# Software-pipelining the slot computation in `scatter_rows` on the Vector engine

A Trainium2 kernel in raw Bass, reviewed for correctness before it was run.

## The reference

~~~python
import numpy as np
import jax
import jax.numpy as jnp
def _softmax(x, axis=-1):
    return jax.nn.softmax(x, axis=axis)
def _gelu(x):
    return jax.nn.gelu(x, approximate=True)
def _silu(x):
    return jax.nn.silu(x)
def _sigmoid(x):
    return jax.nn.sigmoid(x)
def _layernorm(x, axis=-1, eps=1e-05):
    m = jnp.mean(x, axis=axis, keepdims=True)
    v = jnp.var(x, axis=axis, keepdims=True)
    return (x - m) / jnp.sqrt(v + eps)
def _scatter_add(tgt, idx, src, axis=0):
    return tgt.at[idx].add(src)
def _segment_sum(src, seg, n):
    return jax.ops.segment_sum(src, seg, n)
kernel_name = 'mk_gnn_resnorm_d4_gnn_r16_f038f3'
def setup_inputs(seed: int=0):
    np.random.seed(seed)
    _w = jnp.asarray
    def _rec_inputs():
        import jax
        import jax.numpy as jnp
        _gk = jax.random.key(seed)
        x = 0.4998 + 0.2888 * jax.random.normal(jax.random.fold_in(_gk, 1), (6250, 32), jnp.float32)
        src = jax.random.randint(jax.random.fold_in(_gk, 2), (200000,), 0, 6250, jnp.int32)
        dst = jnp.minimum((6250 * jax.random.uniform(jax.random.fold_in(_gk, 3), (200000,)) ** 2.0).astype(jnp.int32), 99999)
        _o = jnp.argsort(dst, stable=True)
        src = src[_o]
        dst = dst[_o]
        edge_attr_32 = -0.00010739 + 0.99994 * jax.random.normal(jax.random.fold_in(_gk, 12), (200000, 32), jnp.float32)
        edge_weight = jax.random.uniform(jax.random.fold_in(_gk, 14), (200000,), jnp.float32, 0.0, 1)
        return (x, src, dst, edge_attr_32, edge_weight)
    x, src, dst, edge_attr_32, edge_weight = _rec_inputs()
    def _L0_gnn_setup():
        import jax, jax.numpy as jnp
        import numpy as np
        NUM_LAYERS = 3
        ALPHA = 0.9
        N_NODES = 6250
        N_CLASSES = 32
        N_EDGES = 200000
        def _gcn_norm(edge_index, edge_weight, num_nodes):
            row, col = (edge_index[0], edge_index[1])
            deg = jax.ops.segment_sum(edge_weight, col, num_segments=num_nodes)
            deg_inv_sqrt = jnp.where(deg > 0, jax.lax.rsqrt(jnp.maximum(deg, 1e-38)), 0.0)
            return deg_inv_sqrt[row] * edge_weight * deg_inv_sqrt[col]
        key = jax.random.key(seed)
        k1, k2, k3 = jax.random.split(key, 3)
        y = jax.random.uniform(k1, (N_NODES, N_CLASSES), dtype=jnp.float32)
        edge_index = jax.random.randint(k2, (2, N_EDGES), 0, N_NODES, dtype=jnp.int64)
        edge_weight = jax.random.uniform(k3, (N_EDGES,), dtype=jnp.float32)
        return {'y': y, 'edge_index': edge_index, 'edge_weight': edge_weight}
    _L0_gnn_all = _L0_gnn_setup()
    _L0_gnn_in = {k: v for k, v in _L0_gnn_all.items() if k in ()}
    del _L0_gnn_all
    def _L1_gnn_setup():
        import jax, jax.numpy as jnp
        import numpy as np
        N_NODES = 6250
        N_EDGES = 25000
        D = 32
        EH = 128
        STEPS = 6
        def _gru_cell(x, h, wih, whh, bih, bhh):
            gi = x @ wih.T + bih
            gh = h @ whh.T + bhh
            ir, iz, inn = jnp.split(gi, 3, axis=-1)
            hr, hz, hn = jnp.split(gh, 3, axis=-1)
            r = jax.nn.sigmoid(ir + hr)
            z = jax.nn.sigmoid(iz + hz)
            n = jnp.tanh(inn + r * hn)
            return (1.0 - z) * n + z * h
        key = jax.random.key(seed)
        ks = jax.random.split(key, 12)
        s = 0.05
        return {'n_feat': jax.random.normal(ks[0], (N_NODES, D), jnp.float32), 'e_feat': jax.random.normal(ks[1], (N_EDGES, D), jnp.float32), 'src': jax.random.randint(ks[2], (N_EDGES,), 0, N_NODES, jnp.int32), 'dst': jax.random.randint(ks[3], (N_EDGES,), 0, N_NODES, jnp.int32), 'lin0_w': jax.random.normal(ks[4], (D, D), jnp.float32) * s, 'lin0_b': jnp.zeros((D,), jnp.float32), 'en1_w': jax.random.normal(ks[5], (EH, D), jnp.float32) * s, 'en1_b': jnp.zeros((EH,), jnp.float32), 'en2_w': jax.random.normal(ks[6], (D * D, EH), jnp.float32) * s, 'en2_b': jnp.zeros((D * D,), jnp.float32), 'conv_bias': jnp.zeros((D,), jnp.float32), 'gru_wih': jax.random.normal(ks[7], (3 * D, D), jnp.float32) * s, 'gru_whh': jax.random.normal(ks[8], (3 * D, D), jnp.float32) * s, 'gru_bih': jnp.zeros((3 * D,), jnp.float32), 'gru_bhh': jnp.zeros((3 * D,), jnp.float32)}
    _L1_gnn_all = _L1_gnn_setup()
    _L1_gnn_in = {k: v for k, v in _L1_gnn_all.items() if k in ('lin0_w', 'lin0_b', 'en1_w', 'en1_b', 'en2_w', 'en2_b', 'conv_bias', 'gru_wih', 'gru_whh', 'gru_bih', 'gru_bhh')}
    del _L1_gnn_all
    def _L2_gnn_setup():
        import jax, jax.numpy as jnp
        import numpy as np
        N_NODES = 6250
        key = jax.random.key(seed)
        k1, k2, k3, k4 = jax.random.split(key, 4)
        features = jax.random.normal(k1, (N_NODES, 32), dtype=jnp.float32)
        src = jax.random.randint(k2, (100000,), 0, N_NODES, dtype=jnp.int64)
        dst = jax.random.randint(k3, (100000,), 0, N_NODES, dtype=jnp.int64)
        weight = jax.random.normal(k4, (32, 32), dtype=jnp.float32) * (1.0 / np.sqrt(32.0))
        bias = jnp.zeros((32,), dtype=jnp.float32)
        return {'features': features, 'src': src, 'dst': dst, 'weight': weight, 'bias': bias}
    _L2_gnn_all = _L2_gnn_setup()
    _L2_gnn_in = {k: v for k, v in _L2_gnn_all.items() if k in ('weight', 'bias')}
    del _L2_gnn_all
    def _L3_gnn_setup():
        import jax, jax.numpy as jnp
        import numpy as np
        key = jax.random.key(seed)
        k1, k2 = jax.random.split(key)
        N, E, F = (6250, 100000, 32)
        edge_index = jax.random.randint(k1, (2, E), 0, N, dtype=jnp.int64)
        input_feature = jax.random.normal(k2, (N, F), dtype=jnp.float32)
        return {'edge_index': edge_index, 'input_feature': input_feature}
    _L3_gnn_all = _L3_gnn_setup()
    _L3_gnn_in = {k: v for k, v in _L3_gnn_all.items() if k in ()}
    del _L3_gnn_all
    return {'x': x, 'src': src, 'dst': dst, 'edge_attr_32': edge_attr_32, 'edge_weight': edge_weight, 'L1_gnn_lin0_w': _L1_gnn_in['lin0_w'], 'L1_gnn_lin0_b': _L1_gnn_in['lin0_b'], 'L1_gnn_en1_w': _L1_gnn_in['en1_w'], 'L1_gnn_en1_b': _L1_gnn_in['en1_b'], 'L1_gnn_en2_w': _L1_gnn_in['en2_w'], 'L1_gnn_en2_b': _L1_gnn_in['en2_b'], 'L1_gnn_conv_bias': _L1_gnn_in['conv_bias'], 'L1_gnn_gru_wih': _L1_gnn_in['gru_wih'], 'L1_gnn_gru_whh': _L1_gnn_in['gru_whh'], 'L1_gnn_gru_bih': _L1_gnn_in['gru_bih'], 'L1_gnn_gru_bhh': _L1_gnn_in['gru_bhh'], 'L2_gnn_weight': _L2_gnn_in['weight'], 'L2_gnn_bias': _L2_gnn_in['bias']}
def reference(x, src, dst, edge_attr_32, edge_weight, L1_gnn_lin0_w, L1_gnn_lin0_b, L1_gnn_en1_w, L1_gnn_en1_b, L1_gnn_en2_w, L1_gnn_en2_b, L1_gnn_conv_bias, L1_gnn_gru_wih, L1_gnn_gru_whh, L1_gnn_gru_bih, L1_gnn_gru_bhh, L2_gnn_weight, L2_gnn_bias):
    import jax
    import jax.numpy as jnp
    def _L0_gnn_ref(y, edge_index, edge_weight):
        import jax, jax.numpy as jnp
        import numpy as np
        NUM_LAYERS = 3
        ALPHA = 0.9
        N_NODES = 6250
        N_CLASSES = 32
        N_EDGES = 200000
        def _gcn_norm(edge_index, edge_weight, num_nodes):
            row, col = (edge_index[0], edge_index[1])
            deg = jax.ops.segment_sum(edge_weight, col, num_segments=num_nodes)
            deg_inv_sqrt = jnp.where(deg > 0, jax.lax.rsqrt(jnp.maximum(deg, 1e-38)), 0.0)
            return deg_inv_sqrt[row] * edge_weight * deg_inv_sqrt[col]
        num_nodes = y.shape[0]
        row, col = (edge_index[0], edge_index[1])
        norm = _gcn_norm(edge_index, edge_weight, num_nodes)
        res = (1.0 - ALPHA) * y
        out = y
        for _ in range(NUM_LAYERS):
            msg = norm[:, None] * out[row]
            agg = jax.ops.segment_sum(msg, col, num_segments=num_nodes)
            out = jnp.clip(agg * ALPHA + res, 0.0, 1.0)
        return out
    def _L1_gnn_ref(n_feat, e_feat, src, dst, lin0_w, lin0_b, en1_w, en1_b, en2_w, en2_b, conv_bias, gru_wih, gru_whh, gru_bih, gru_bhh):
        import jax, jax.numpy as jnp
        import numpy as np
        N_NODES = 6250
        N_EDGES = 25000
        D = 32
        EH = 128
        STEPS = 6
        def _gru_cell(x, h, wih, whh, bih, bhh):
            gi = x @ wih.T + bih
            gh = h @ whh.T + bhh
            ir, iz, inn = jnp.split(gi, 3, axis=-1)
            hr, hz, hn = jnp.split(gh, 3, axis=-1)
            r = jax.nn.sigmoid(ir + hr)
            z = jax.nn.sigmoid(iz + hz)
            n = jnp.tanh(inn + r * hn)
            return (1.0 - z) * n + z * h
        n_nodes = n_feat.shape[0]
        out = jax.nn.relu(n_feat @ lin0_w.T + lin0_b)
        h = out
        eh = jax.nn.relu(e_feat @ en1_w.T + en1_b)
        w_e = (eh @ en2_w.T + en2_b).reshape(-1, D, D)
        for _ in range(STEPS):
            msg = jnp.einsum('ei,eio->eo', out[src], w_e)
            agg = jax.ops.segment_sum(msg, dst, num_segments=n_nodes) + conv_bias
            m = jax.nn.relu(agg)
            h = _gru_cell(m, h, gru_wih, gru_whh, gru_bih, gru_bhh)
            out = h
        return out
    def _L2_gnn_ref(features, src, dst, weight, bias):
        import jax, jax.numpy as jnp
        import numpy as np
        N_NODES = 6250
        n = features.shape[0]
        ones = jnp.ones(src.shape[0], dtype=features.dtype)
        deg_out = jax.ops.segment_sum(ones, src, num_segments=n)
        deg_in = jax.ops.segment_sum(ones, dst, num_segments=n)
        norm_src = jax.lax.rsqrt(jnp.maximum(deg_out, 1.0))
        norm_dst = jax.lax.rsqrt(jnp.maximum(deg_in, 1.0))
        h = features * norm_src[:, None]
        msgs = h[src]
        agg = jax.ops.segment_sum(msgs, dst, num_segments=n)
        agg = agg * norm_dst[:, None]
        out = agg @ weight + bias
        return jax.nn.relu(out)
    def _L3_gnn_ref(edge_index, input_feature):
        import jax, jax.numpy as jnp
        import numpy as np
        N = input_feature.shape[0]
        row, col = (edge_index[0], edge_index[1])
        w = jnp.where(row != col, 1.0, 0.0).astype(input_feature.dtype)
        loop = jnp.arange(N, dtype=row.dtype)
        row_f = jnp.concatenate([row, loop])
        col_f = jnp.concatenate([col, loop])
        w_f = jnp.concatenate([w, jnp.ones((N,), dtype=input_feature.dtype)])
        deg = jax.ops.segment_sum(w_f, col_f, num_segments=N)
        dis = jnp.where(deg > 0, jax.lax.rsqrt(deg), 0.0)
        ew = dis[row_f] * w_f * dis[col_f]
        out = jax.ops.segment_sum(ew[:, None] * input_feature[row_f], col_f, num_segments=N)
        return out
    edge_index = jnp.stack([src, dst])
    x = _layernorm(x + _L0_gnn_ref(x, edge_index, edge_weight), axis=-1)
    x = _layernorm(x + _L1_gnn_ref(x, edge_attr_32, src, dst, L1_gnn_lin0_w, L1_gnn_lin0_b, L1_gnn_en1_w, L1_gnn_en1_b, L1_gnn_en2_w, L1_gnn_en2_b, L1_gnn_conv_bias, L1_gnn_gru_wih, L1_gnn_gru_whh, L1_gnn_gru_bih, L1_gnn_gru_bhh), axis=-1)
    x = _layernorm(x + _L2_gnn_ref(x, src, dst, L2_gnn_weight, L2_gnn_bias), axis=-1)
    x = _layernorm(x + _L3_gnn_ref(edge_index, x), axis=-1)
    return x
_drawn_inputs = setup_inputs
def setup_inputs(seed=0):
    import zlib
    import numpy as np
    out = dict(_drawn_inputs(seed))
    spreads = {'L1_gnn_lin0_b': (0.0, 0.1),
     'L1_gnn_en1_b': (0.0, 0.1),
     'L1_gnn_en2_b': (0.0, 0.1),
     'L1_gnn_conv_bias': (0.0, 0.1),
     'L1_gnn_gru_bih': (0.0, 0.1),
     'L1_gnn_gru_bhh': (0.0, 0.1),
     'L2_gnn_bias': (0.0, 0.1)}
    factors = {}
    for name, (base, spread) in spreads.items():
        noise = np.random.default_rng([zlib.crc32(name.encode()), seed]).standard_normal(out[name].shape)
        drawn = base * np.exp(spread * noise) if base else spread * noise
        out[name] = jnp.asarray(drawn.astype(out[name].dtype))
    for name, factor in factors.items():
        out[name] = (out[name] * factor).astype(out[name].dtype)
    return out
~~~

## The kernel before

This version passed the check below.

Parts that the change does not touch are left out, as marked.

~~~python
from contextlib import ExitStack, contextmanager
import concourse.bass as bass
from concourse import mybir
from concourse.alu_op_type import AluOpType as ALU
F32 = mybir.dt.float32
BF16 = mybir.dt.bfloat16
F16 = mybir.dt.float16
I32 = mybir.dt.int32
U32 = mybir.dt.uint32
ACT = mybir.ActivationFunctionType
AX = mybir.AxisListType.X
P = 128
NODES, D, EDGES, K = 6250, 32, 200000, 128
EQ, ET = 125, 1600
NQ, NM = 98, 64
WN = 16
NC = NM // WN
HI, LO = 25, 16
NW = HI * LO
TC, L, BODIES = 8, 4, 62
TP = L * TC * BODIES
OQ, OC = 124, 16
GATE = 4 * D
META = 5
ROW = META + D
STEPS0, STEPS1, ALPHA, EPS = 3, 6, 0.9, 1e-5
ST, SBODIES = 16, 50
HT, HBODIES = 40, 20
FULL = NODES // NM
REST = NODES - FULL * NM
assert EQ * ET == EDGES and TP >= EDGES // P + NW and OQ * OC == TP and NW >= NQ * NC
@contextmanager
def phase(nc, *names):
    with ExitStack() as ctx:
        sems = [ctx.enter_context(nc.semaphore(n)) for n in names]
# ... lines 36 to 40 left out
        nc.all_engine_barrier()
class Chain:
    def __init__(self, eng, sem, base=0):
        self.eng, self.sem, self.base, self.n = eng, sem, base, 0
    def __call__(self, ins):
        self.n += 1
        ins.then_inc(self.sem, 1)
        self.eng.wait_ge(self.sem, self.base + self.n)
def peeled(eng, count, ahead=1):
    yield from range(ahead)
    with eng.Fori(ahead, count) as i:
        yield i
def is_first(i):
    return isinstance(i, int) and i == 0
def wait_after_first(eng, sem, value):
    if not is_first(value):
        eng.wait_ge(sem, value)
def hold(eng, sem):
    eng.sem_inc(sem, 1)
class Mem:
    pass
# ... lines 62 to 65 left out
def prepare_edges(nc, m, src, dst, weight):
    with phase(nc, "edges_in", "prep", "iotas") as (block, edges_in, prep, iotas):
# ... lines 68 to 78 left out
        def _(dve):
            do = Chain(dve, prep)
            do(nc.vector.memset(m.zeros[:, :], 0.0))
            V = nc.vector
# ... lines 83 to 85 left out
            do(V.tensor_copy(m.pcol[:, :], m.pcol_i[:, :]))
            do(V.tensor_scalar(m.ident[:, :], m.iota[:, 0:P], m.pcol[:, 0:1], None, ALU.is_equal))
            do(V.tensor_tensor(m.fold[:, :], m.ident[:, 0:D], m.ident[:, D:2 * D], ALU.add))
            do(V.tensor_tensor(m.fold[:, :], m.fold[:, :], m.ident[:, 2 * D:3 * D], ALU.add))
            do(V.tensor_tensor(m.fold[:, :], m.fold[:, :], m.ident[:, 3 * D:4 * D], ALU.add))
            do(V.tensor_scalar(m.earlier[:, :], m.iota[:, 0:P], m.pcol[:, 0:1], None, ALU.is_gt))
            do(V.tensor_scalar(m.others[:, :], m.iota[:, 0:P], m.pcol[:, 0:1], None, ALU.is_le))
            do(V.memset(m.ones_b[:, :], 1.0))
            do(V.memset(m.ones_f[:, :], 1.0))
            do(V.memset(m.zero_b[:, :], 0.0))
            do(V.tensor_scalar_add(m.node1[:, :], m.iota[:, 0:WN], 1.0))
            dve.wait_ge(edges_in, 48)
            meta_i = m.meta.bitcast(I32).rearrange("q (t r) -> q t r", r=META)
            meta_f = m.meta.rearrange("q (t r) -> q t r", r=META)
            do(V.tensor_copy(meta_i[:, :, 0], m.src[:, :]))
            do(V.tensor_scalar(m.tmp_i[:, :], m.dst[:, :], WN - 1, None, ALU.bitwise_and))
            do(V.tensor_scalar_add(meta_f[:, :, 1], m.tmp_i[:, :], 1.0))
            do(V.tensor_copy(meta_f[:, :, 2], m.wcol[:, :]))
            do(V.tensor_tensor(meta_f[:, :, 3], m.src[:, :], m.dst[:, :], ALU.not_equal))
            do(V.memset(meta_f[:, :, 4], 1.0))
            for out, x, shift, mask in ((m.win, m.dst, 4, 0xffff), (m.whi, m.dst, 8, 0xffff), (m.wlo, m.dst, 4, 15),
                                        (m.shi, m.src, 6, 0xffff), (m.slo, m.src, 0, 63)):
                do(V.tensor_scalar(m.tmp_i[:, :], x[:, :], shift, mask, ALU.logical_shift_right, ALU.bitwise_and))
                do(V.tensor_copy(out[:, :], m.tmp_i[:, :]))
def onehots(nc, out, digit, iota, n, w):
    return nc.vector.tensor_tensor(out, digit.unsqueeze(2).broadcast_to([EQ, n, w]),
                                   iota[0:EQ, 0:w].unsqueeze(1).broadcast_to([EQ, n, w]), ALU.is_equal)
def count_windows(nc, m):
    with phase(nc, "hots", "counted", "stored", "filled") as (block, hots, counted, stored, filled):
        @block.vector
        def _(dve):
            with dve.Fori(0, HBODIES) as i:
                for h in range(2):
                    dve.wait_ge(counted, i * 2 + h + 1)
                    c = bass.ds(i * 2 * HT + h * HT, HT)
                    onehots(nc, m.hot_hi[h], m.whi[:, c], m.iota, HT, HI).then_inc(hots, 1)
                    onehots(nc, m.hot_lo[h], m.wlo[:, c], m.iota, HT, LO).then_inc(hots, 1)
# ... lines 123 to 131 left out
                    for t in range(HT):
                        mm = nc.tensor.matmul(m.ps_count, m.hot_hi[h][:, t, :], m.hot_lo[h][:, t, :],
                                              start=False, stop=False, skip_group_check=True)
                    mm.then_inc(counted, 1)
            nc.tensor.matmul(m.ps_count, m.zero_b[0:1, 0:HI], m.zero_b[0:1, 0:LO], start=False, stop=True,
                             skip_group_check=True).then_inc(counted, 1)
        @block.sync
        def _(sp):
            for c in range(OC):
                sp.dma_start(m.slots.rearrange("(s t) r -> s (t r)", t=TP)[:, c * OQ * ROW:(c + 1) * OQ * ROW],
                             m.zeros[:, 0:OQ * ROW]).then_inc(filled, 16)
            sp.wait_ge(hots, 4 * HBODIES + 1)
            sp.dma_start(m.row_dram.rearrange("(h l) -> h l", l=LO), m.count[:, :]).then_inc(stored, 16)
            sp.wait_ge(stored, 16)
            sp.dma_start(m.cnt[:, :], m.row_dram.unsqueeze(0).broadcast_to([P, NW])).then_inc(stored, 16)
            sp.wait_ge(stored, 32)
            sp.wait_ge(filled, 16 * OC)
def place_windows(nc, m):
    with phase(nc, "placed") as (block, placed):
        @block.vector
        def _(dve):
            do = Chain(dve, placed)
            V = nc.vector
            do(V.tensor_scalar_add(m.cnt[:, :], m.cnt[:, :], float(P - 1)))
            do(V.tensor_copy(m.cnt_i[:, :], m.cnt[:, :]))
            do(V.tensor_scalar(m.cnt_i[:, :], m.cnt_i[:, :], 7, None, ALU.logical_shift_right))
            do(V.tensor_copy(m.tiles[:, :], m.cnt_i[:, :]))
            do(V.tensor_scalar_max(m.tiles[:, :], m.tiles[:, :], 1.0))
            a, b = m.tiles, m.scan0
            shift = 1
            while shift < NW:
                do(V.tensor_copy(b[:, 0:shift], a[:, 0:shift]))
                do(V.tensor_tensor(b[:, shift:NW], a[:, shift:NW], a[:, 0:NW - shift], ALU.add))
                a, b = b, (m.scan1 if b is m.scan0 else m.scan0)
                shift *= 2
            do(V.tensor_tensor(m.first[:, :], a[:, :], m.tiles[:, :], ALU.subtract))
            do(V.tensor_scalar_mul(m.first_slot[:, :], m.first[:, :], float(P)))
            for c in range(OC):
                do(V.tensor_scalar_add(m.tnum[:, :], m.pcol[:, :], float(OQ * c)))
                do(V.tensor_scalar(b[0:OQ, :], m.first[0:OQ, :], m.tnum[0:OQ, 0:1], None, ALU.is_le))
                do(V.scalar_tensor_tensor(m.owner[:, c, :], a[0:OQ, :], m.tnum[0:OQ, 0:1], b[0:OQ, :],
                                          ALU.is_gt, ALU.mult))
def scatter_rows(nc, m, attr):
    attr_v = attr.rearrange("(q t) f -> q t f", t=ET)
    with phase(nc, "hot_ready", "ranked", "slot_read", "row_meta", "srchot", "srccount",
               "attr_a", "attr_b", "scat_a", "scat_b", "own", "held_sp", "held_pool") as (
            block, hot_ready, ranked, slot_read, row_meta, srchot, srccount, attr_a, attr_b, scat_a, scat_b, own,
            held_sp, held_pool):
        attr_in, scattered = (attr_a, attr_b), (scat_a, scat_b)
        @block.sync
        def _(sp):
            for i in peeled(sp, SBODIES):
                for h in range(2):
                    wait_after_first(sp, scattered[h], i * 16 * ST)
                    hold(sp, held_sp)
                    sp.dma_start(m.rows[h][:, :, META:ROW],
                                 attr_v[:, bass.ds(i * 2 * ST + h * ST, ST), :]).then_inc(attr_in[h], 16)
        @block.gpsimd
        def _(pool):
            with pool.Fori(0, SBODIES) as i:
                for h in range(2):
                    pool.wait_ge(row_meta, i * 2 + h + 1)
                    pool.wait_ge(attr_in[h], i * 16 + 16)
                    hold(pool, held_pool)
                    for t in range(ST):
                        nc.gpsimd.indirect_dma_start(
                            m.slots, bass.IndirectOffsetOnAxis(ap=m.slot_u[h][:, t:t + 1], axis=0),
                            m.rows[h][:, t, :], None).then_inc(scattered[h], 16)
            for h in range(2):
                pool.wait_ge(scattered[h], SBODIES * 16 * ST)
        @block.vector
        def _(dve):
            V = nc.vector
            chain = 8
            V.memset(m.ring[6], 0.0).then_inc(own, 1)
            V.memset(m.ring[7], 0.0).then_inc(hot_ready, 1)
            dve.wait_ge(own, 1)
            dve.wait_ge(hot_ready, 1)
            dve.sem_inc(slot_read, 2)
            for i in peeled(dve, SBODIES):
                for h in range(2):
                    do = Chain(dve, own, 1 + i * 2 * chain + h * chain)
                    c = bass.ds(i * 2 * ST + h * ST, ST)
                    do(V.tensor_copy(m.win_now[h], m.win[:, c]))
                    dve.wait_ge(srccount, i * 2 + h + 1)
                    onehots(nc, m.hot_shi[h], m.shi[:, c], m.iota, ST, NQ).then_inc(srchot, 1)
                    onehots(nc, m.hot_slo[h], m.slo[:, c], m.iota, ST, NM).then_inc(srchot, 1)
                    def hot(t):
                        V.tensor_scalar(m.ring[(h * ST + t) % 8], m.iota_h[0:EQ, :], m.win_now[h][:, t:t + 1], None,
                                        ALU.is_equal).then_inc(hot_ready, 1)
                    hot(0)
                    hot(1)
                    for t in range(ST):
                        if t + 2 < ST:
                            hot(t + 2)
                        n = i * 2 * ST + h * ST + t
                        dve.wait_ge(ranked, n + 1)
                        ins = V.tensor_tensor_reduce(
                            out=m.junk[t % 2], in0=m.ring[(h * ST + t) % 8], in1=m.ps_rank[t % 2],
                            scale=1.0, scalar=0.0, op0=ALU.mult, op1=ALU.add, accum_out=m.slot_f[h][:, t:t + 1])
                        ins.then_inc(slot_read, 1)
                    dve.wait_ge(slot_read, i * 2 * ST + h * ST + ST + 2)
                    do(V.tensor_copy(m.slot_i, m.slot_f[h]))
                    do(V.tensor_scalar(m.slot_t, m.slot_i, 7, None, ALU.logical_shift_right))
                    do(V.tensor_scalar(m.slot_p, m.slot_i, P - 1, None, ALU.bitwise_and))
                    do(V.tensor_copy(m.slot_tf, m.slot_t))
                    do(V.tensor_copy(m.slot_pf, m.slot_p))
                    wait_after_first(dve, scattered[h], i * 16 * ST)
                    do(V.scalar_tensor_tensor(m.slot_u[h], m.slot_pf, float(TP), m.slot_tf, ALU.mult, ALU.add))
                    do(V.tensor_copy(m.rows[h][:, :, 0:META],
                                     m.meta[:, bass.ds((i * 2 * ST + h * ST) * META, ST * META)]
                                     .rearrange("q (t r) -> q t r", r=META)))
                    dve.sem_inc(row_meta, 1)
                    assert do.n == chain
            dve.wait_ge(srccount, 2 * SBODIES + 3)
            V.tensor_copy(m.deg_out[:, :], m.ps_src).then_inc(own, 1)
        @block.tensor
        def _(pe):
            mm = nc.tensor.matmul
            for b in range(2):
                mm(m.ps_rank[b], m.ones_f[0:1, 0:EQ], m.first_slot[0:1, :], start=True, stop=False,
                   skip_group_check=True)
            mm(m.ps_src, m.zero_b[0:1, 0:NQ], m.zero_b[0:1, 0:NM], start=True, stop=False,
               skip_group_check=True).then_inc(srccount, 2)
            with pe.Fori(0, SBODIES) as i:
                for h in range(2):
                    pe.wait_ge(srchot, i * 4 + h * 2 + 2)
                    for t in range(ST):
                        s = mm(m.ps_src, m.hot_shi[h][:, t, :], m.hot_slo[h][:, t, :], start=False, stop=False,
                               skip_group_check=True)
                    s.then_inc(srccount, 1)
                    for t in range(ST):
                        n = i * 2 * ST + h * ST + t
                        now, r = m.ps_rank[t % 2], h * ST + t
                        pe.wait_ge(hot_ready, n + 2)
                        pe.wait_ge(slot_read, n + 1)
                        mm(now, m.others[0:EQ, 0:EQ], m.ring[(r + 6) % 8], start=False, stop=False,
                           skip_group_check=True)
                        mm(now, m.ones_b[0:EQ, 0:EQ], m.ring[(r + 7) % 8], start=False, stop=False,
                           skip_group_check=True)
                        mm(now, m.earlier[0:EQ, 0:EQ], m.ring[r % 8], start=False, stop=True,
                           skip_group_check=True).then_inc(ranked, 1)
            mm(m.ps_src, m.zero_b[0:1, 0:NQ], m.zero_b[0:1, 0:NM], start=False, stop=True,
               skip_group_check=True).then_inc(srccount, 1)
def encode_edges(nc, m):
    slots_v = m.slots.rearrange("(s t) r -> s (t r)", t=TP)
    with phase(nc, "rows_a", "rows_b", "rows_c", "rows_d", "meta_kept", "masked", "degs", "turned", "turned_sb",
               "eh_ps", "biased", "relu", "eh_out_a", "eh_out_b", "eh_out_c", "eh_out_d", "deg_sb",
               "deg_out_a", "deg_out_b", "deg_out_c", "deg_out_d", "held_sp") as (block, *sems):
        rows_in, (meta_kept, masked, degs, turned, turned_sb, eh_ps, biased, relu) = sems[0:4], sems[4:12]
        eh_out, deg_sb, deg_out, held_sp = sems[12:16], sems[16], sems[17:21], sems[21]
        def staged(eng, first, second, lag):
            for i in peeled(eng, BODIES, ahead=2):
                for h in range(L):
                    first(i, i * L + h, h)
                    if h >= lag:
                        second(i, i * L + h - lag, h - lag)
                    elif not is_first(i):
                        second(i - 1, i * L + h - lag, h - lag + L)
            for h in range(L - lag, L):
                second(BODIES - 1, (BODIES - 1) * L + h, h)
        @block.sync
        def _(sp):
            with sp.Fori(0, BODIES) as i:
                for h in range(L):
                    n = i * L + h
                    sp.wait_ge(meta_kept, n * 2 + 2)
                    hold(sp, held_sp)
                    sp.wait_ge(degs, n + 1)
                    hold(sp, held_sp)
                    sp.dma_start(m.rowin[h], slots_v[:, bass.ds(n * TC * ROW, TC * ROW)]).then_inc(rows_in[h], 16)
        @block.vector
        def _(dve):
            V = nc.vector
            dve.sem_inc(meta_kept, 2 * L)
            dve.sem_inc(biased, 2)
            def unpack(i, n, h):
                dve.wait_ge(rows_in[h], i * 16 + 16)
                rows = m.rowin[h].rearrange("s (t r) -> s t r", r=ROW)
                V.tensor_copy(m.src_t[:, bass.ds(n * TC, TC)].bitcast(F32), rows[:, :, 0])
                V.tensor_copy(m.meta_t[:, bass.ds(n * TC * 3, TC * 3)].rearrange("s (t r) -> s t r", r=3),
                              rows[:, :, 1:4]).then_inc(meta_kept, 1)
                dve.wait_ge(turned, n * 2 + 2)
                V.tensor_copy(m.attr[h % 2].rearrange("s (t f) -> s t f", f=D),
                              rows[:, :, META:ROW]).then_inc(meta_kept, 1)
                dve.wait_ge(degs, n + 1)
                V.tensor_tensor(m.mask[h], rows[:, :, 1].unsqueeze(2).broadcast_to([P, TC, WN]),
                                m.node1[:, :].unsqueeze(1).broadcast_to([P, TC, WN]),
                                ALU.is_equal).then_inc(masked, 1)
            def bias(i, n, h):
                for g in range(2):
                    dve.wait_ge(eh_ps, n * 2 + g + 5)
                    dve.wait_ge(relu, n * 2 + g + 1)
                    V.tensor_tensor(m.eh_pre[g], m.ps_eh[g], m.en1_b[:, :], ALU.add).then_inc(biased, 1)
            staged(dve, unpack, bias, 2)
        @block.tensor
        def _(pe):
            pe.sem_inc(degs, L)
            pe.sem_inc(turned, 4)
            pe.sem_inc(eh_ps, 4)
            def turn_and_sum(i, n, h):
                rows = m.rowin[h].rearrange("s (t r) -> s t r", r=ROW)
                pe.wait_ge(rows_in[h], i * 16 + 16)
                pe.wait_ge(meta_kept, n * 2 + 2 + 2 * L)
# ... lines 336 to 341 left out
                for t in range(TC):
                    s = nc.tensor.matmul(m.ps_deg[:, t * WN:(t + 1) * WN], rows[:, t, 2:META],
                                         m.mask[h][:, t, :], start=True, stop=True)
                s.then_inc(degs, 1)
# ... lines 346 to 353 left out
        def _(act):
            act.sem_inc(turned_sb, 2)
            act.sem_inc(relu, 2)
            act.sem_inc(deg_sb, 1)
            def copies(i, n, h):
                for g in range(2):
# ... lines 360 to 365 left out
                act.wait_ge(deg_sb, n + 2)
                act.dma_start(m.deg_dram[:, bass.ds(n * TC * WN, TC * WN)], m.deg_s[h]).then_inc(deg_out[h], 16)
            def rectify(i, n, h):
                wait_after_first(act, eh_out[h], i * 16)
# ... lines 370 to 373 left out
                act.wait_ge(relu, n * 2 + 4)
                act.dma_start(m.eh_dram[:, bass.ds(n * TC * K, TC * K)], m.eh[h]).then_inc(eh_out[h], 16)
            staged(act, copies, rectify, 2)
            for h in range(L):
# ... lines 378 to 381 left out
def node_degrees(nc, m):
    with phase(nc, "deg_in", "summed", "copied", "rooted", "own") as (block, deg_in, summed, copied, rooted, own):
# ... lines 384 to 397 left out
        def _(dve):
            V = nc.vector
            do = Chain(dve, own)
            dve.wait_ge(summed, 1)
            psd = m.ps_degree.rearrange("q (c j n) -> q c j n", c=NC, j=3)
            per = lambda x: x.rearrange("q (c n) -> q c n", c=NC)
            do(V.tensor_copy(per(m.deg_w), psd[:, :, 0, :]))
            do(V.tensor_scalar(m.positive, m.deg_w, 0.0, 2.0 ** 15, ALU.is_gt, ALU.mult))
            do(V.tensor_scalar_max(m.deg_w, m.deg_w, 1e-38))
            do(V.tensor_scalar_add(per(m.inv_self), psd[:, :, 1, :], 1.0))
            do(V.tensor_scalar_max(per(m.inv_in), psd[:, :, 2, :], 1.0))
            do(V.tensor_scalar_max(m.inv_out, m.deg_out[:, :], 1.0))
            dve.sem_inc(copied, 1)
            dve.wait_ge(rooted, 4)
            for x in (m.deg_w, m.inv_self, m.inv_in, m.inv_out):
                do(V.reciprocal(x, x))
            do(V.tensor_tensor(m.inv_w, m.deg_w, m.positive, ALU.mult))
        @block.scalar
        def _(act):
            act.wait_ge(copied, 1)
            nc.scalar.activation(m.deg_w, m.deg_w, ACT.Sqrt, scale=2.0 ** 30).then_inc(rooted, 1)
            for x in (m.inv_self, m.inv_in, m.inv_out):
                nc.scalar.activation(x, x, ACT.Sqrt).then_inc(rooted, 1)
def edge_pass(nc, m, weight, after, edge_matrices=False):
    per = 2 if weight is not None else 1
    GT = 16 * TC
    with phase(nc, "idx_a", "idx_b", "idx_c", "idx_d", "gath_a", "gath_b", "gath_c", "gath_d",
               "eh_a", "eh_b", "eh_c", "eh_d", "st_a", "st_b", "st_c", "st_d", "masked", "made", "summed",
               "g_done", "g_sb", "s_sb", "grouped", "pj_sb", "folded", "out_sb", "held_sp", "held_pool") as (
            block, *sems):
        idx_in, gathered, eh_in, stored = sems[0:4], sems[4:8], sems[8:12], sems[12:16]
        masked, made, summed, g_done, g_sb, s_sb, grouped, pj_sb, folded, out_sb, held_sp, held_pool = sems[16:28]
        def skewed(eng, first, second, third):
            for i in peeled(eng, BODIES, ahead=2):
                for h in range(L):
                    for f in first:
                        f(i, i * L + h, h)
                    for f, lag in ((second, 1), (third, 2)):
                        if h >= lag:
                            f(i, i * L + h - lag, h - lag)
                        elif not is_first(i):
                            f(i - 1, i * L + h - lag, h - lag + L)
            n = BODIES * L
# ... lines 441 to 444 left out
        def _(pool):
            with pool.Fori(0, BODIES) as i:
                for h in range(L):
# ... lines 448 to 450 left out
                    if edge_matrices:
                        pool.wait_ge(made, n + 1)
                    hold(pool, held_pool)
                    for t in range(TC):
                        nc.gpsimd.indirect_dma_start(
                            m.xs[h][:, t * D:(t + 1) * D], None, m.node_dram,
                            bass.IndirectOffsetOnAxis(ap=m.idx[h][:, t:t + 1], axis=0)).then_inc(gathered[h], 16)
            for h in range(L):
                pool.wait_ge(gathered[h], BODIES * GT)
        @block.sync
        def _(sp):
            for i in peeled(sp, BODIES):
                for h in range(L):
                    n = i * L + h
                    wait_after_first(sp, gathered[h], i * GT)
                    hold(sp, held_sp)
                    sp.dma_start(m.idx[h], m.src_t[:, bass.ds(n * TC, TC)]).then_inc(idx_in[h], 16)
                    if edge_matrices:
                        sp.wait_ge(g_done, n * TC + TC)
                        hold(sp, held_sp)
                        sp.dma_start(m.eh[h], m.eh_dram[:, bass.ds(n * TC * K, TC * K)]).then_inc(eh_in[h], 16)
        @block.vector
        def _(dve):
            V = nc.vector
            if edge_matrices:
                dve.sem_inc(made, L)
            def meta(n, word):
                return m.meta_t[:, bass.ds(n * TC * 3, TC * 3)].rearrange("s (t r) -> s t r", r=3)[:, :, word]
            with dve.Fori(0, BODIES) as i:
                for h in range(L):
                    n = i * L + h
                    dve.wait_ge(summed, n + 1)
                    if edge_matrices:
                        dve.wait_ge(made, n + 1)
                    V.tensor_tensor(m.mask[h], meta(n, 0).unsqueeze(2).broadcast_to([P, TC, WN]),
                                    m.node1[:, :].unsqueeze(1).broadcast_to([P, TC, WN]),
                                    ALU.is_equal).then_inc(masked, 1)
                    if weight is not None:
                        dve.wait_ge(masked, n * 2 + 1)
                        V.tensor_tensor(m.mask[h], m.mask[h], meta(n, weight).unsqueeze(2).broadcast_to([P, TC, WN]),
                                        ALU.mult).then_inc(masked, 1)
                    if edge_matrices:
                        dve.wait_ge(masked, n + 1)
                        dve.wait_ge(gathered[h], i * GT + GT)
                        dve.wait_ge(g_done, (n - 1 + L) * TC)
                        V.tensor_tensor(
                            m.spread[h % 2],
                            m.xs[h].rearrange("s (t i) -> s t i", i=D).unsqueeze(3).broadcast_to([P, TC, D, WN]),
                            m.mask[h].unsqueeze(2).broadcast_to([P, TC, D, WN]), ALU.mult).then_inc(made, 1)
        @block.tensor
        def _(pe):
            mm = nc.tensor.matmul
            pe.sem_inc(summed, L)
            pe.sem_inc(folded, L)
            if edge_matrices:
                pe.sem_inc(grouped, 2)
                pe.sem_inc(g_done, L * TC)
            def sum_rows(i, n, h):
                pe.wait_ge(gathered[h], i * GT + GT)
# ... lines 510 to 542 left out
            if edge_matrices:
                skewed(pe, (sum_rows, outer), group, fold)
            else:
                for i in peeled(pe, BODIES):
                    for h in range(L):
                        sum_rows(i, i * L + h, h)
                        project(i, i * L + h, h)
        @block.scalar
        def _(act):
            copy = ACT.Copy
            act.sem_inc(s_sb, 1)
            act.sem_inc(out_sb, 1)
            if edge_matrices:
                act.sem_inc(g_sb, 4)
                act.sem_inc(pj_sb, 2)
            def copy_sums(i, n, h):
                act.wait_ge(summed, n + 1 + L)
                act.wait_ge(folded, n + 1)
                for j in range(4):
                    rows = slice(D * j, D * (j + 1))
                    nc.scalar.activation(m.s_diag[h][rows, :, j, :],
                                         m.ps_s[rows, :].rearrange("i (a n) -> i a n", n=WN), copy).then_inc(s_sb, 1)
            def copy_outer(i, n, h):
                for t in range(TC):
# ... lines 567 to 573 left out
            def store(i, n, h):
# ... lines 575 to 577 left out
                act.wait_ge(out_sb, n + 2)
                act.dma_start(m.part_dram[bass.ds(n * TC * WN, TC * WN), :], m.part[h]).then_inc(stored[h], 16)
            if edge_matrices:
                skewed(act, (copy_sums, copy_outer), copy_groups, store)
            else:
                for i in peeled(act, BODIES):
                    for h in range(L):
                        copy_sums(i, i * L + h, h)
# ... lines 586 to 588 left out
def add_tiles(nc, m):
    with phase(nc, "parts_a", "parts_b", "parts_c", "parts_d", "agg") as (block, *sems):
# ... lines 591 to 598 left out
        def _(pe):
# ... lines 600 to 606 left out
            pe.wait_ge(agg, 1)
def by_node(x, rows=NM):
    return x.unsqueeze(2).broadcast_to([NQ, rows, D])
def by_feature(x, rows=NM):
    return x[:, 0:D].unsqueeze(1).broadcast_to([NQ, rows, D])
def feats(x):
    return x.rearrange("q (m f) -> q m f", f=D)
def layer_norm(nc, m, do, to_act, from_act, x, y):
    V = nc.vector
    do(V.tensor_tensor(x, x, y, ALU.add))
    do(V.tensor_reduce(m.stat, feats(x), AX, ALU.add))
    do(V.tensor_scalar_mul(m.stat, m.stat, 1.0 / D))
    do(V.tensor_tensor(feats(x), feats(x), by_node(m.stat), ALU.subtract))
    do(V.tensor_tensor(y, x, x, ALU.mult))
    do(V.tensor_reduce(m.stat, feats(y), AX, ALU.add))
    do(V.tensor_scalar(m.stat, m.stat, 1.0 / D, EPS, ALU.mult, ALU.add))
    do.eng.sem_inc(to_act, 1)
    do.eng.wait_ge(from_act, 1)
    do(V.reciprocal(m.stat, m.stat))
    do(V.tensor_tensor(feats(x), feats(x), by_node(m.stat), ALU.mult))
def root_for_norm(nc, m, act, to_act, from_act):
    act.wait_ge(to_act, 1)
# ... lines 629 to 633 left out
def load_everything(nc, m, x, w):
    with phase(nc, "cleared", "loaded") as (block, cleared, loaded):
        @block.vector
        def _(dve):
            do = Chain(dve, cleared)
            for t in (m.x, m.en1, m.lin0, m.gru_i, m.gru_h):
                do(nc.vector.memset(t, 0.0))
        @block.sync
        def _(sp):
            sp.wait_ge(cleared, 5)
            n = 0
            def load(out, in_):
                nonlocal n
                sp.dma_start(out, in_).then_inc(loaded, 16)
                n += 16
            def spread(x, rows, times):
                return x.unsqueeze(0).unsqueeze(0).broadcast_to([rows, times, x.shape[0]])
            load_nodes(sp, m.x, x, loaded)
            n += 32
# ... lines 653 to 659 left out
            for j in range(4):
                rows = slice(D * j, D * (j + 1))
                load(m.en2_b[rows, :], w["en2_b"].rearrange("(i o) -> i o", o=D))
                load(m.w2[rows, :], w["w2"])
                load(m.en1[rows, j * K:(j + 1) * K], w["en1"])
                load(m.lin0[rows, j * D:(j + 1) * D], w["lin0"])
                load(m.gru_i[rows, j * GATE:j * GATE + 3 * D], w["wih"])
                load(m.gru_h[rows, j * GATE:j * GATE + 2 * D], w["whh"][:, 0:2 * D])
                load(m.gru_h[rows, j * GATE + 3 * D:(j + 1) * GATE], w["whh"][:, 2 * D:3 * D])
            sp.wait_ge(loaded, n)
    with phase(nc, "own") as (block, own):
        @block.vector
        def _(dve):
            do = Chain(dve, own)
            V = nc.vector
            do(V.tensor_tensor(m.gate_b[:, 0:2 * D], m.bias_i[:, 0:2 * D], m.bias_h[:, 0:2 * D], ALU.add))
            do(V.tensor_copy(m.gate_b[:, 2 * D:3 * D], m.bias_i[:, 2 * D:3 * D]))
            do(V.tensor_copy(m.gate_b[:, 3 * D:GATE], m.bias_h[:, 2 * D:3 * D]))
def propagate(nc, m):
    def scaled_state(src):
        with phase(nc, "ready", "stored", "own") as (block, ready, stored, own):
            @block.vector
            def _(dve):
                do = Chain(dve, own)
                do(nc.vector.tensor_tensor(feats(m.y), feats(src), by_node(m.inv_w), ALU.mult))
                dve.sem_inc(ready, 1)
            @block.sync
            def _(sp):
                store_nodes(sp, m, m.y, ready, stored)
    scaled_state(m.x)
    with nc.Fori(0, STEPS0):
        edge_pass(nc, m, 1, m.fold)
        add_tiles(nc, m)
        with phase(nc, "ready", "stored", "own") as (block, ready, stored, own):
            @block.vector
            def _(dve):
                V = nc.vector
                do = Chain(dve, own)
                do(V.tensor_scalar_mul(m.y, m.x, 1.0 - ALPHA))
                for c in range(NC):
                    part = slice(c * WN * D, (c + 1) * WN * D)
                    do(V.tensor_tensor(feats(m.h[:, part]), feats(m.agg[c]),
                                       by_node(m.inv_w[:, c * WN:(c + 1) * WN], WN), ALU.mult))
                do(V.scalar_tensor_tensor(m.h, m.h, ALPHA, m.y, ALU.mult, ALU.add))
                do(V.tensor_scalar(m.h, m.h, 0.0, 1.0, ALU.max, ALU.min))
                do(V.tensor_tensor(feats(m.y), feats(m.h), by_node(m.inv_w), ALU.mult))
                dve.sem_inc(ready, 1)
            @block.sync
# ... lines 708 to 733 left out
def first_state(nc, m):
    with phase(nc, "turned", "turned_sb", "out_ps", "biased", "ready", "stored") as (
# ... lines 736 to 751 left out
        def _(dve):
            dve.wait_ge(out_ps, 1)
            for c in range(NC):
                nc.vector.tensor_tensor(feats(m.h[:, c * WN * D:(c + 1) * WN * D]), feats(m.agg[c]),
                                        by_feature(m.lin0_b, WN), ALU.add).then_inc(biased, 1)
        @block.sync
        def _(sp):
            store_nodes(sp, m, m.h, ready, stored)
def gru(nc, m):
    gates = m.gates.rearrange("q (m g) -> q m g", g=GATE)
    part = lambda j: gates[:, :, j * D:(j + 1) * D]
    with phase(nc, "biased", "relu", "turned", "turned_sb", "gate_ps", "gate_sb", "sig", "pre_n", "tanh",
# ... lines 764 to 766 left out
        def _(dve):
            V = nc.vector
            do = Chain(dve, own)
            for c in range(NC):
                V.tensor_tensor(feats(m.y[:, c * WN * D:(c + 1) * WN * D]), feats(m.agg[c]),
                                by_feature(m.conv_b, WN), ALU.add).then_inc(biased, 1)
            for g in range(16):
                dve.wait_ge(gate_ps, g + 1)
                V.tensor_tensor(gates[:, 4 * g:4 * g + 4, :], m.ps_p2[g % 2].rearrange("q (m g) -> q m g", g=GATE),
                                m.gate_b.unsqueeze(1).broadcast_to([NQ, 4, GATE]), ALU.add).then_inc(gate_sb, 1)
            dve.wait_ge(sig, 1)
            do(V.tensor_tensor(part(0), part(0), part(3), ALU.mult))
# ... lines 779 to 828 left out
def graph_conv(nc, m):
# ... lines 830 to 832 left out
    with phase(nc, "own") as (block, own):
        @block.vector
        def _(dve):
            V = nc.vector
# ... lines 837 to 843 left out
def self_loop_conv(nc, m):
# ... lines 845 to 847 left out
    with phase(nc, "own") as (block, own):
        @block.vector
        def _(dve):
            V = nc.vector
# ... lines 852 to 866 left out
def build(nc, x, src, dst, attr, weight, w, out):
    m = Mem()
    with ExitStack() as whole:
        def make(stack):
            def sb(name, shape, dt=F32, halves=0):
                if halves:
                    return [stack.enter_context(nc.sbuf_tensor(f"sb_{name}{i}", shape, dt))[:] for i in range(halves)]
                return stack.enter_context(nc.sbuf_tensor(f"sb_{name}", shape, dt))[:]
            return sb
        sb = make(whole)
        dram = lambda name, shape, dt=F32: nc.dram_tensor(name, shape, dt, kind="Internal").ap()
# ... lines 878 to 883 left out
        psum = lambda name, n: whole.enter_context(nc.psum_tensor(name, [P, n, 512], F32))[:]
# ... lines 885 to 990 left out
def kernel(x, src, dst, edge_attr_32, edge_weight, L1_gnn_lin0_w, L1_gnn_lin0_b, L1_gnn_en1_w, L1_gnn_en1_b,
# ... lines 992 to 998 left out
    def put(name, a):
        arrays[name] = np.ascontiguousarray(a)
        return nc.dram_tensor(name, arrays[name].shape, mybir.dt.from_np(arrays[name].dtype), kind="ExternalInput").ap()
# ... lines 1002 to 1012 left out
    out = nc.dram_tensor("out", (NODES, D), F32, kind="ExternalOutput").ap()
# ... lines 1014 to 1016 left out
~~~

## The change

The Vector engine used to finish each half of sixteen tiles with a serial chain that turned ranks into slot numbers and copied the metadata words, and the TensorEngine idled meanwhile. The chain becomes `place`, seven steps that run one at a time between the rank reductions of the next half, so each step's latency hides behind work already in flight. The window copy gets its own semaphore `win_ready`, and its wait moves behind the two one-hot builds. Two bodies are peeled so that the previous half's indices are plain integers where no earlier scatter exists, and the last half is placed after the loop.

~~~diff
--- before.py
+++ after.py
@@ -173,11 +173,11 @@
                                           ALU.is_gt, ALU.mult))
 def scatter_rows(nc, m, attr):
     attr_v = attr.rearrange("(q t) f -> q t f", t=ET)
     with phase(nc, "hot_ready", "ranked", "slot_read", "row_meta", "srchot", "srccount",
-               "attr_a", "attr_b", "scat_a", "scat_b", "own", "held_sp", "held_pool") as (
+               "attr_a", "attr_b", "scat_a", "scat_b", "own", "win_ready", "held_sp", "held_pool") as (
             block, hot_ready, ranked, slot_read, row_meta, srchot, srccount, attr_a, attr_b, scat_a, scat_b, own,
-            held_sp, held_pool):
+            win_ready, held_sp, held_pool):
         attr_in, scattered = (attr_a, attr_b), (scat_a, scat_b)
         @block.sync
         def _(sp):
             for i in peeled(sp, SBODIES):
@@ -201,49 +201,60 @@
                 pool.wait_ge(scattered[h], SBODIES * 16 * ST)
         @block.vector
         def _(dve):
             V = nc.vector
-            chain = 8
             V.memset(m.ring[6], 0.0).then_inc(own, 1)
             V.memset(m.ring[7], 0.0).then_inc(hot_ready, 1)
             dve.wait_ge(own, 1)
             dve.wait_ge(hot_ready, 1)
             dve.sem_inc(slot_read, 2)
-            for i in peeled(dve, SBODIES):
+            def place(step, i, n, h):
+                if step > 0:
+                    dve.wait_ge(own, n * 6 + step + 1)
+                if step == 0:
+                    dve.wait_ge(slot_read, n * ST + ST + 2)
+                    V.tensor_copy(m.slot_i, m.slot_f[h]).then_inc(own, 1)
+                elif step == 1:
+                    V.tensor_scalar(m.slot_t, m.slot_i, 7, None, ALU.logical_shift_right).then_inc(own, 1)
+                elif step == 2:
+                    V.tensor_scalar(m.slot_p, m.slot_i, P - 1, None, ALU.bitwise_and).then_inc(own, 1)
+                elif step == 3:
+                    V.tensor_copy(m.slot_tf, m.slot_t).then_inc(own, 1)
+                elif step == 4:
+                    V.tensor_copy(m.slot_pf, m.slot_p).then_inc(own, 1)
+                elif step == 5:
+                    wait_after_first(dve, scattered[h], i * 16 * ST)
+                    V.scalar_tensor_tensor(m.slot_u[h], m.slot_pf, float(TP), m.slot_tf,
+                                           ALU.mult, ALU.add).then_inc(own, 1)
+                else:
+                    V.tensor_copy(m.rows[h][:, :, 0:META], m.meta[:, bass.ds(n * ST * META, ST * META)]
+                                  .rearrange("q (t r) -> q t r", r=META)).then_inc(row_meta, 1)
+            for i in peeled(dve, SBODIES, ahead=2):
                 for h in range(2):
-                    do = Chain(dve, own, 1 + i * 2 * chain + h * chain)
-                    c = bass.ds(i * 2 * ST + h * ST, ST)
-                    do(V.tensor_copy(m.win_now[h], m.win[:, c]))
-                    dve.wait_ge(srccount, i * 2 + h + 1)
+                    half = i * 2 + h
+                    c = bass.ds(half * ST, ST)
+                    V.tensor_copy(m.win_now[h], m.win[:, c]).then_inc(win_ready, 1)
+                    dve.wait_ge(srccount, half + 1)
                     onehots(nc, m.hot_shi[h], m.shi[:, c], m.iota, ST, NQ).then_inc(srchot, 1)
                     onehots(nc, m.hot_slo[h], m.slo[:, c], m.iota, ST, NM).then_inc(srchot, 1)
+                    dve.wait_ge(win_ready, half + 1)
                     def hot(t):
                         V.tensor_scalar(m.ring[(h * ST + t) % 8], m.iota_h[0:EQ, :], m.win_now[h][:, t:t + 1], None,
                                         ALU.is_equal).then_inc(hot_ready, 1)
                     hot(0)
                     hot(1)
                     for t in range(ST):
                         if t + 2 < ST:
                             hot(t + 2)
-                        n = i * 2 * ST + h * ST + t
-                        dve.wait_ge(ranked, n + 1)
-                        ins = V.tensor_tensor_reduce(
+                        dve.wait_ge(ranked, half * ST + t + 1)
+                        V.tensor_tensor_reduce(
                             out=m.junk[t % 2], in0=m.ring[(h * ST + t) % 8], in1=m.ps_rank[t % 2],
-                            scale=1.0, scalar=0.0, op0=ALU.mult, op1=ALU.add, accum_out=m.slot_f[h][:, t:t + 1])
-                        ins.then_inc(slot_read, 1)
-                    dve.wait_ge(slot_read, i * 2 * ST + h * ST + ST + 2)
-                    do(V.tensor_copy(m.slot_i, m.slot_f[h]))
-                    do(V.tensor_scalar(m.slot_t, m.slot_i, 7, None, ALU.logical_shift_right))
-                    do(V.tensor_scalar(m.slot_p, m.slot_i, P - 1, None, ALU.bitwise_and))
-                    do(V.tensor_copy(m.slot_tf, m.slot_t))
-                    do(V.tensor_copy(m.slot_pf, m.slot_p))
-                    wait_after_first(dve, scattered[h], i * 16 * ST)
-                    do(V.scalar_tensor_tensor(m.slot_u[h], m.slot_pf, float(TP), m.slot_tf, ALU.mult, ALU.add))
-                    do(V.tensor_copy(m.rows[h][:, :, 0:META],
-                                     m.meta[:, bass.ds((i * 2 * ST + h * ST) * META, ST * META)]
-                                     .rearrange("q (t r) -> q t r", r=META)))
-                    dve.sem_inc(row_meta, 1)
-                    assert do.n == chain
+                            scale=1.0, scalar=0.0, op0=ALU.mult, op1=ALU.add,
+                            accum_out=m.slot_f[h][:, t:t + 1]).then_inc(slot_read, 1)
+                        if 1 <= t <= 7 and not (is_first(i) and h == 0):
+                            place(t - 1, i if h == 1 else i - 1, half - 1, 1 - h)
+            for step in range(7):
+                place(step, SBODIES - 1, 2 * SBODIES - 1, 1)
             dve.wait_ge(srccount, 2 * SBODIES + 3)
             V.tensor_copy(m.deg_out[:, :], m.ps_src).then_inc(own, 1)
         @block.tensor
         def _(pe):
~~~

## The check

The check is the build for the chip, then a run in the instruction-level simulator with its race detector on. The run must end, and the outputs must be finite and agree with the reference within bounds. The ways it can end:

A. it passes
B. a data race: two accesses to the same memory (SBUF, PSUM or DRAM) that nothing orders, a PSUM bank conflict among them
C. a semaphore race: a wait that different increments can meet, or an increment or clear that is not ordered with a wait and can change what the wait sees
D. deadlock or hang: instructions wait on each other for ever, whether the build finds the cycle, the simulator stops, or the run times out
E. NaN or inf turns up in an output or on the way
F. wrong values: finite, but they differ from the reference by more than the check allows
G. a read of memory that was never written or still holds another tile's data, or an access out of bounds
H. the build refuses the kernel: no space, an operand or instruction that the hardware rules do not allow, or a check of the builder such as low-precision accumulation
I. the chip stops the program with an error

## The review, before the run

**Counts on `own`.** The memset gives 1. Steps 0 to 5 of each half give 6, and step 6 signals `row_meta` instead. `dve.wait_ge(own, n * 6 + step + 1)` therefore asks for every earlier half plus steps 0..step-1 of half n. For n=0, step 5 the wait is 6 = 1+5; for n=99, step 6 it is 601 = 1+594+6. Only the Vector engine increments it, in program order.

**Scratch reuse.** `slot_i`, `slot_t`, `slot_p`, `slot_tf` and `slot_pf` are single buffers. Each read-after-write is covered by the `own` wait. Step 6 of half n waits for all six increments, so step 0 of half n+1 cannot overwrite a buffer still being read.

**`slot_f[h]`.** Step 0 waits `slot_read >= n * ST + ST + 2`: two seeded plus all sixteen reductions of half n. The two reductions of the next half already issued write the other buffer. Half n+2 writes `slot_f[h]` again only after step 1 has waited for step 0 to complete. The last wait is 99*16+18 = 1602, and the total is 2+1600.

**`slot_u[h]` and `rows[h]` against the scatter.** Step 5 waits `scattered[h] >= i * 16 * ST`, which is all scatters of that parity through body i-1. The body index is right: `i if h == 1 else i - 1`, with parity `1 - h`. Body i's scatter cannot start early, because the Pool engine needs `row_meta` from step 6. Step 6 follows an `own` wait covering `slot_u`, and its completion carries the increment, so the Pool's wait orders both reads. The attribute DMA writes disjoint words and is unchanged.

**Peeling.** Half 0 places nothing. Halves 1 to 99 place halves 0 to 98 at t=1..7, which gives exactly seven steps, and the tail places half 99 with body 49. With `ahead=2`, the halves of body 0 are placed with integer `i` 0, so `wait_after_first` skips them. Symbolic `i` starts at 2, so `i - 1` is at least 1.

**`win_now[h]`.** `win_ready` reaches `half + 1` after each copy and is waited on before `hot(0)`. The readers two halves back are ordered through `hot_ready`, the TensorEngine and `ranked`.

**The lost drain between halves.** This place deserves the least trust: the old chain waited for all reductions before the next half began. At the new boundary, the `ranked` wait for tile 15 implies that the TensorEngine had passed `slot_read >= 16`, so reduction 13 is complete. `hot(0)`, `hot(1)` and `hot(2)` overwrite ring entries last read by reductions 8, 9 and 10 and by matmuls up to tile 12, all finished. `junk[0]` is rewritten by the next half's tile 0, whose matmul needed `slot_read >= 17`, hence reduction 14.

**PSUM.** `ps_rank` is still guarded in both directions by `ranked` and `slot_read`. The next half's `ps_src` matmuls can now begin sooner after reduction 15. The two must be in different banks: `ps_src` opens with `start=True` after the `ps_rank` seeds, and the Trainium skill's PSUM page says that such a matmul clears the written bits of its whole bank, which would have lost the seeds in the earlier version. No `place` step touches PSUM.

**Deadlock.** Placing half n waits for the scatter of half n-2. That scatter's `row_meta` was issued during half n-1, and its attribute load waits only for half n-4. No cycle forms.

**Build and bounds.** The semaphore names and the unpacking agree in order. `half * ST` reaches 1584+16 = 1600, and the metadata slice reaches 7920+80 = 8000. Expressions such as `i - 1` and `i * L + h - lag` are already used elsewhere. The number of register-valued waits per body is about the same.

**Numerics.** The same operations run on the same data.

The residual risk is that the omitted allocation code aliases a scratch buffer, or that Vector registers run short.

Chances: A 92%, B 3%, C 1%, D 1%, E 0%, F 1%, G 0.5%, H 1%, I 0.5%.

Forecast: A

## The result

The version passed the check.

## Why

No run with a part left out is shown. The earlier version passed with the serial chain, and this one passed with the chain spread over the next half. The explanation below is counted from the code.

**Single scratch buffers.** `slot_i`, `slot_t`, `slot_p`, `slot_tf` and `slot_pf` have one copy each. What orders them is `dve.wait_ge(own, n * 6 + step + 1)`. The memset of `m.ring[6]` gives 1 and steps 0 to 5 give 6 per half, so each step s above 0 of half n waits for every earlier step that signals `own`. Step 6 waits for all six, so step 0 of the next half overwrites nothing that is still being read.

Had step 6 also incremented `own`, the count would have grown by 7 per half. Step 1 of half 1 waits for 8, and 1+7 would have met that before step 0 of half 1 had run. Keeping the old 8 per half in the formula would have waited for increments that never come.

**Rank results.** Step 0 waits `slot_read >= n * ST + ST + 2`. That is the two seeded counts and all reductions through half n. The two reductions of the next half issued before it write the other `slot_f`.

**Buffers that the Pool engine reads.** Step 5 waits for `scattered[h]` with `i if h == 1 else i - 1` and parity `1 - h`. For half n this is the scatter of half n-2. Step 6 then writes `rows[h]` and carries `.then_inc(row_meta, 1)` on its own completion, after a wait that covers `slot_u[h]`.

The `i - 1` matters. In `place`, step 5 stands before step 6. With plain `i` at h = 0, from body 1 on, step 5 would wait for the scatter of the very half being placed, and the Pool engine starts that scatter only after step 6 has raised `row_meta`. Neither would move.

**Number of placements.** `1 <= t <= 7` gives seven steps. Half 0 places nothing, halves 1 to 99 place 0 to 98, and the loop after the body places 99. `row_meta` therefore reaches 100, the value of the Pool engine's last wait on it. Body 0 is always an integer in both positions because of `ahead=2`, so `wait_after_first` skips its wait.

**The boundary without a drain.** A hot written at tile t is read by the matmuls of tiles t, t+1 and t+2. When the new half begins, `ranked` has covered tile 15, so `hot(0)` to `hot(2)` overwrite entries whose last matmul was tile 12 at the latest. Entries 6 and 7 carry tiles 14 and 15 into the new half. `hot(6)` is issued at t = 4, after the wait on `ranked` for t = 3, so the matmuls that needed them are done.

The reductions are covered too. The matmul of tile 15 had waited for 16 on `slot_read` within the half's count, which means reductions 0 to 13. The next half's tile 0 needed one more than its base of 16, hence reduction 14, before `junk[0]` is rewritten.

**Not settled.** The allocation lines are left out, so bank placement and the absence of aliasing rest on the passing run and on inference. No timing is shown, so whether the TensorEngine idles less is not run.

## On a chip

Nothing shown ran on a chip. The Trainium skill's VectorE page reports stale same-engine reads where no semaphore stands between two operations; in the code every read of a `place` scratch value has an `own` wait before it, so that hazard looks closed for those values. The gain in time stays open.

## The review in hindsight

The forecast was right. The step that decided it was the count on `own` ("For n=0, step 5 the wait is 6 = 1+5; for n=99, step 6 it is 601 = 1+594+6"), together with mapping the placed half to its body and parity. Those two steps close two ways in which this deferral could have broken: a wait met early, and a wait for the half's own scatter.

It also looked in the right place for what the change had removed, the wait for all reductions between halves, and derived the weaker order left by `ranked` and `slot_read`.

One small gap remains. The ring check stops at `hot(2)` and does not follow entries 6 and 7, which carry the previous half's last two tiles into the next half's first matmuls. The wait on `ranked` for t = 3, which stands before the write by `hot(6)` at t = 4, closes this, but the review did not say so.

The separation of the `ps_src` and `ps_rank` banks was argued from the earlier version's pass, not from an allocation line, and the review presented it as an inference.

## What to carry to other kernels

When a serial chain is deferred into the next trip, recount its semaphore from the initial value: increments per trip, the first and last waits, and whether any step changed which semaphore it signals. Map each deferred step to the trip whose data it handles, and check that no wait asks for an event that the step itself, or a step after it, must release. Then list what the removed drain used to order, and find for each pair the chain of waits that still orders it.
